# A change to a kernel

A Trainium2 kernel in raw Bass. Each change is traced through the code before it is run; then its result is given, and at the end why.

## The inputs

From the reference program:

~~~python
kernel_name = 'mk_decoder_postln_d1_seqx_r4_4b4b1f'
~~~

The reference program's inputs, by name, type and shape:

~~~text
x: float32 [4, 512, 512]
ctx_1024: float32 [4, 512, 256]
L0_attn_Wq: float32 [512, 512]
L0_attn_Wk: float32 [512, 512]
L0_attn_Wv: float32 [512, 512]
L0_attn_Wo: float32 [512, 512]
L0_xattn_Wq: float32 [128, 256]
L0_xattn_bq: float32 [128]
L0_xattn_Wk: float32 [128, 256]
L0_xattn_bk: float32 [128]
L0_ffn_gate_w: float32 [8, 512]
L0_ffn_W: float32 [512, 512]
L0_ffn_atoms: float32 [64, 4096]
L0_ffn_expert_atom_weights: float32 [8, 64]
L0_ffn_importance: float32 [8, 4096]
L0_ffn_mask_idx: int32 [4096]
~~~

## The kernel

This version passes the check below. Parts that the changes do not touch are left out, as marked.

~~~python
from contextlib import ExitStack
import concourse.bass as bass
from concourse import mybir
P = 128
B, T, D = 4, 512, 512
HEADS, DK = 32, 16
KC = D // P
TILES = T // P
ROUNDS = 2 * B
HR = HEADS // 2
FR = HR * DK
GROUPS = HR // 4
BLOCKS = 2 * TILES - 1
COLS = T + T - P
SLOTS = 8
C, DX = 256, 128
CC = C // P
E, ATOMS, NS = 8, 64, 4096
CHUNKS = NS // P
EG = 4
TOK = B * T
TT = TOK // P
J = 2 * TOK // P + E - 1
ZERO_COLS, ZERO_REP = 256, 16
ZERO_DMAS = D * D * E // (P * ZERO_COLS * ZERO_REP)
NEG = -1e30
EPS = 1e-5
# ... lines 28 to 31 left out
ALU = mybir.AluOpType
ACT = mybir.ActivationFunctionType
AX = mybir.AxisListType
Q_PART = (0, 0, 0, 1, 1, 2)
K_PART = (0, 1, 2, 0, 1, 0)
NP_ = len(Q_PART)
ROWS = NP_ * DK
MROWS = ROWS + 3
class Common:
    def __init__(self, nc, ctx):
        sb = lambda name, shape, dt: ctx.enter_context(nc.sbuf_tensor(name, shape, dt))
        self.id_f = sb("id_f", [P, P], F32)
        self.zeros = sb("zeros", [P, ZERO_COLS], F32)
def attention_plan():
    s_items = [(0, a) for a in range(HR // 4)] + [(i, a) for i in range(1, TILES) for a in range(HR // 2)]
    def project(kinds, r):
        return [(k, r, n) for k in kinds for n in range(TILES if k == "proj_v" else 2)]
    def spread(steps, among):
        out, done = [], 0
        for n, item in enumerate(among):
            out.append(item)
            until = len(steps) * (n + 1) // len(among)
            out += steps[done:until]
            done = until
        return out
    plan = [("split_x", 0)] + project(("proj_q", "proj_k", "proj_v"), 0)
    plan += spread(project(("proj_q", "proj_k", "proj_v"), 1), [("score_max", 0, *s) for s in s_items])
    plan.append(("max_t", 0))
    groups = 0
    for r in range(ROUNDS):
        ahead = []
        if r + 2 < ROUNDS:
            ahead = project(("proj_q", "proj_k"), r + 2)
            if r % 2 == 0:
                plan.append(("split_x", r // 2 + 1))
        if r == 0:
            ahead.insert(1, ("entry_w", 0))
        for n in range(2 if 1 <= r <= CHUNKS // EG // 2 else 0):
            ahead.insert(3 * n + 1, ("entry_v", groups))
            ahead.insert(3 * n + 3, ("entry_s", groups))
            groups += 1
        put = 0
        maxima, done = ([("score_max", r + 1, *s) for s in s_items] if r + 1 < ROUNDS else []), 0
        first, last = 2, HR - 2
        for n in range(HR):
            plan.append(("score_exp", r, n))
            until = len(maxima) * min(max(n + 1 - first, 0), last - first) // (last - first)
            plan += maxima[done:until]
            done = until
            until = len(ahead) * (n + 1) // HR
            plan += ahead[put:until]
            put = until
            if n >= 5 and n % 4 == 1:
                plan.append(("pv", r, n // 4 - 1))
            if n >= 7 and n % 4 == 3:
                plan.append(("o_t", r, n // 4 - 1))
            if n == HR - 2 and r + 1 < ROUNDS:
                plan.append(("max_t", r + 1))
        tail = project(("proj_v",), r + 2) if r + 2 < ROUNDS else []
        plan += tail[0:0] + [("pv", r, GROUPS - 1)] + tail[0:1] + [("o_t", r, GROUPS - 1)] + tail[1:]
    return plan
def attention(nc, c, x_t, wq_t, wk_t, wv_t, parts_dram, o_dram, idx_row, idx_col, atoms, eaw, imp_t, s_dram):
    plan = attention_plan()
    general = [s for s in plan if s[0] in ("proj_q", "proj_k", "proj_v", "max_t", "o_t", "entry_w", "entry_v", "entry_s")]
    bank_of = {s: (n % 2, n // 2) for n, s in enumerate(general)}
    s_order = {s: n for n, s in enumerate(s for s in plan if s[0] == "score_max")}
    p_order = {s: n for n, s in enumerate(s for s in plan if s[0] in ("proj_q", "proj_k"))}
    with ExitStack() as ctx:
        sb = lambda name, shape, dt: ctx.enter_context(nc.sbuf_tensor(name, shape, dt))
        sem = lambda name: ctx.enter_context(nc.semaphore(name))
        x_raw = sb("x_raw", [P, KC, T], F32)
        x_hi = sb("x_hi", [P, KC, T], F32R)
        x_lo = sb("x_lo", [P, KC, T], F32R)
        w_hi = sb("w_hi", [P, 3, KC, D], F32R)
        w_lo = sb("w_lo", [P, 3, KC, D], F32R)
        q_st = sb("q_st", [P, 2, HR, T], BF16)
        k_st = sb("k_st", [P, 2, HR, T], BF16)
        v_sb = sb("v_sb", [P, 2, TILES, HR, DK + 1], F32)
        probs = sb("probs", [P, SLOTS, COLS], F32)
        w_raw = probs[:, 0:7, :].rearrange("p s c -> p (s c)")[:, 0:3 * KC * D].rearrange("p (w k n) -> p w k n", w=3, k=KC)
        parts = sb("parts", [P, 2, 3, T], BF16)
        rest = sb("rest", [P, T], F32)
        o_sb = sb("o_sb", [P, T], F32)
        o_n = sb("o_n", [P, 2, TILES, FR], F32)
        r_den = sb("r_den", [P, 2, TILES, 4], F32)
        n_max = sb("n_max", [P, HR, TILES], F32)
        masked = sb("masked", [P, 2, T], BF16)
        m_rest = sb("m_rest", [TILES * HR, P], F32)
        m_part = sb("m_part", [TILES * HR, 3, P], BF16)
        mask = sb("mask", [P, 2, P], BF16)
        mask_e = sb("mask_e", [P, 2, P], BF16)
        id_b = sb("id_b", [P, P], BF16)
        row_i = sb("row_i", [P, EG * P], I32)
        col_i, col_f = sb("col_i", [P, CHUNKS], I32), sb("col_f", [P, CHUNKS], F32)
        same = sb("same", [P, EG, P], F32)
        after = sb("after", [P, P], BF16)
        earlier = sb("earlier", [P, P], BF16)
        atom_sb = sb("atom_sb", [ATOMS, EG * P], F32)
        imp = sb("imp", [P, CHUNKS, E], F32)
        ew, ew_t = sb("ew", [E, ATOMS], F32), sb("ew_t", [ATOMS, E], F32)
        st = sb("st", [E, 4], F32)
        value = sb("value", [P, EG, E], F32)
        e_value = sb("e_value", [P, CHUNKS, E], F32)
        e_index = sb("e_index", [P, CHUNKS], I32)
        dup = sb("dup", [P, CHUNKS], F32)
        place_i, high_i = sb("place_i", [P, CHUNKS], I32), sb("high_i", [P, CHUNKS], I32)
        place, spare_i, spare = sb("place", [P, CHUNKS], F32), sb("spare_i", [P, CHUNKS], I32), sb("spare", [P, CHUNKS], F32)
        ps_g = [ctx.enter_context(nc.psum_tensor(f"ps_g{i}", [P, T], F32)) for i in range(2)]
        ps_s = [ctx.enter_context(nc.psum_tensor(f"ps_s{i}", [P, T], F32)) for i in range(2)]
        ps_e = [ctx.enter_context(nc.psum_tensor(f"ps_e{i}", [P, T], F32)) for i in range(3)]
        ps_o = ctx.enter_context(nc.psum_tensor("ps_o", [P, T], F32))
        w_loaded = [sem(f"w_loaded{i}") for i in range(3)]
        w_hi_done, w_lo_done = sem("w_hi_done"), sem("w_lo_done")
        x_loaded, x_hi_done, x_lo_done = sem("x_loaded"), sem("x_hi_done"), sem("x_lo_done")
        const_done, fill_done, o_cleared = sem("const_done"), sem("fill_done"), sem("o_cleared")
        g_full = [sem(f"g_full{i}") for i in range(2)]
        g_free = [sem(f"g_free{i}") for i in range(2)]
        part1_done, rest_done, part2_done, part3_done = sem("part1_done"), sem("rest_done"), sem("part2_done"), sem("part3_done")
        part_stored = [sem(f"part_stored{i}") for i in range(2)]
        q_stacked = [sem(f"q_stacked{i}") for i in range(2)]
        k_stacked = [sem(f"k_stacked{i}") for i in range(2)]
        m_stacked = [sem(f"m_stacked{i}") for i in range(2)]
        s_full, s_max_done = sem("s_full"), sem("s_max_done")
        m_step, e_full, exp_done = sem("m_step"), sem("e_full"), sem("exp_done")
        pv_done, o_copied, den_done, norm_done = (
            sem("pv_done"), sem("o_copied"), sem("den_done"), sem("norm_done"))
        o_stored = [sem(f"o_stored{i}") for i in range(2)]
        eaw_in, imp_in, col_in, row_in, atoms_in = sem("eaw_in"), sem("imp_in"), sem("col_in"), sem("row_in"), sem("atoms_in")
        eaw_max, eaw_exp, imp_exp, soft_done = sem("eaw_max"), sem("eaw_exp"), sem("imp_exp"), sem("soft_done")
        entry_link, same_done, dup_done, entry_ready = sem("entry_link"), sem("same_done"), sem("dup_done"), sem("entry_ready")
        zeroed, entry_added = sem("zeroed"), sem("entry_added")
        block = ctx.enter_context(nc.Block())
        def wait_full(eng, step):
            bank, nth = bank_of[step]
            eng.wait_ge(g_full[bank], nth + 1)
            return ps_g[bank]
        def wait_free(eng, step):
            bank, nth = bank_of[step]
            eng.wait_ge(g_free[bank], nth + 1)
        @block.sync
        def _(sp):
            def load_stacks(r):
                if r >= 2:
                    sp.wait_ge(e_full, 2 * HR * (r - 1))
                for i in range(2):
                    sp.wait_ge(part_stored[i], 16 * 2 * (r + 1))
                for src, repeat, first in ((0, 3, 0), (1, 2, 3), (2, 1, 5)):
                    rows = slice(first * DK, (first + repeat) * DK)
                    sp.dma_start(k_st[rows, r % 2], parts_dram[1, r, 0:repeat].rearrange("a (d h) t -> (a d) h t", d=DK)
                                 ).then_inc(k_stacked[r % 2], 16)
                    sp.dma_start(q_st[rows, r % 2], parts_dram[0, r, src].rearrange("(d h) t -> d h t", d=DK).unsqueeze(0)
                                 .broadcast_to([repeat, DK, HR, T])).then_inc(q_stacked[r % 2], 16)
            def load_entries(g):
                if g:
                    sp.wait_ge(same_done, g)
                sp.dma_start(row_i[:], idx_row[g * EG * P:(g + 1) * EG * P].partition_broadcast(P)).then_inc(row_in, 16)
                if g:
                    wait_full(sp, ("entry_v", g - 1))
                sp.dma_start(atom_sb[:], atoms[:, g * EG * P:(g + 1) * EG * P]).then_inc(atoms_in, 16)
            for i, w in enumerate((wq_t, wk_t, wv_t)):
                sp.dma_start(w_raw[:, i], w.rearrange("(k p) n -> p k n", p=P)).then_inc(w_loaded[i], 16)
                if i == 0:
# ... lines 194 to 198 left out
            for step in plan:
                kind, r = step[:2]
                if kind == "split_x" and r + 1 < B:
                    sp.wait_ge(x_hi_done, r + 1)
                    sp.wait_ge(x_lo_done, r + 1)
                    sp.dma_start(x_raw[:], x_t[r + 1].rearrange("(k p) t -> p k t", p=P)).then_inc(x_loaded, 16)
                if kind in ("proj_q", "proj_k"):
                    no, which = p_order[step], int(kind == "proj_k")
                    sp.wait_ge(part3_done, no + 1)
                    sp.dma_start(parts_dram[which, r, :, step[2] * P:(step[2] + 1) * P].rearrange("a p t -> p a t"),
                                 parts[:, no % 2]).then_inc(part_stored[no % 2], 16)
                    if r < 2 and which and step[2]:
                        load_stacks(r)
                if kind == "max_t":
                    sp.wait_ge(m_step, 4 * (r + 1))
                    if r >= 2:
                        sp.wait_ge(e_full, 2 * HR * (r - 1))
                    for n in range(3):
                        sp.dma_start(q_st[ROWS + n:ROWS + n + 1, r % 2].rearrange("o h (i t) -> o (h i) t", i=TILES),
                                     m_part[:, n]
                                     ).then_inc(m_stacked[r % 2], 16)
                    if r == 0:
# ... lines 221 to 224 left out
                        sp.dma_start(s_dram[D * D:].rearrange("(p b) e -> p (b e)", p=P), c.zeros[:, 0:CHUNKS * E]).then_inc(zeroed, 16)
                if kind == "entry_v" and r + 1 < CHUNKS // EG:
                    load_entries(r + 1)
                if kind == "pv" and step[2] == GROUPS - 1 and r + 2 < ROUNDS:
                    load_stacks(r + 2)
                if kind == "o_t" and step[2] == GROUPS - 1:
                    sp.wait_ge(norm_done, GROUPS * (r + 1))
                    sp.dma_start(o_dram[r // 2, :, (r % 2) * FR:(r % 2 + 1) * FR].rearrange("(i p) f -> p i f", p=P),
# ... lines 233 to 237 left out
        def _(pool):
            pool.memset(c.id_f[:], 0.0).then_inc(fill_done, 1)
            pool.memset(mask[:], 0.0).then_inc(fill_done, 1)
            pool.memset(after[:], 1.0).then_inc(fill_done, 1)
            pool.memset(mask_e[:], 0.0).then_inc(fill_done, 1)
            pool.wait_ge(fill_done, 4)
            pool.affine_select(out=c.id_f[:], in_=c.id_f[:], compare_op=ALU.not_equal, fill=1.0, base=0,
                               pattern=[[-1, P]], channel_multiplier=1).then_inc(const_done, 1)
            pool.affine_select(out=mask[:, 0], in_=mask[:, 0], compare_op=ALU.is_ge, fill=NEG, base=0,
                               pattern=[[1, P]], channel_multiplier=-1).then_inc(const_done, 1)
            pool.affine_select(out=mask[:, 1], in_=mask[:, 1], compare_op=ALU.is_ge, fill=NEG, base=0,
                               pattern=[[-1, P]], channel_multiplier=1).then_inc(const_done, 1)
            pool.affine_select(out=mask_e[:, 0], in_=mask_e[:, 0], compare_op=ALU.is_ge, fill=NEG, base=0,
                               pattern=[[1, P]], channel_multiplier=-1).then_inc(const_done, 1)
            pool.affine_select(out=mask_e[:, 1], in_=mask_e[:, 1], compare_op=ALU.is_ge, fill=NEG, base=0,
                               pattern=[[-1, P]], channel_multiplier=1).then_inc(const_done, 1)
            pool.affine_select(out=after[:], in_=after[:], compare_op=ALU.is_ge, fill=0.0, base=-1,
                               pattern=[[-1, P]], channel_multiplier=1).then_inc(const_done, 1)
            pool.memset(c.zeros[:], 0.0).then_inc(const_done, 1)
            pool.iota(spare_i[:], pattern=[[P, CHUNKS]], base=D * D, channel_multiplier=1).then_inc(const_done, 1)
            pool.memset(v_sb[:, :, :, :, DK:DK + 1], 1.0).then_inc(const_done, 1)
            pool.wait_ge(const_done, 9)
            pool.memset(k_st[ROWS:P], 1.0).then_inc(const_done, 1)
            pool.wait_ge(const_done, 10)
            pool.tensor_copy(id_b[:], c.id_f[:]).then_inc(const_done, 1)
            chunk = 0
            for step in plan:
                kind, r = step[:2]
                if kind == "score_exp":
                    if r >= 2 and chunk < CHUNKS and step[2] % 2:
                        if chunk == 0:
                            pool.wait_ge(zeroed, 16 * (ZERO_DMAS + 1))
                        else:
                            pool.wait_ge(entry_added, 16 * chunk)
                        pool.wait_ge(entry_ready, chunk // EG + 1)
                        pool.indirect_dma_start(out=s_dram, out_offset=bass.IndirectOffsetOnAxis(ap=e_index[:, chunk:chunk + 1], axis=0),
                                                in_=e_value[:, chunk], in_offset=None, compute_op=ALU.add).then_inc(entry_added, 16)
                        chunk += 1
                if kind == "split_x" and r:
                    pool.wait_ge(x_hi_done, r + 1)
                    for k in range(KC):
# ... lines 279 to 281 left out
        def _(act):
# ... lines 283 to 288 left out
            for step in plan:
                kind, r = step[:2]
                if kind == "split_x" and r:
                    act.wait_ge(x_loaded, 16 * (r + 1))
                    wait_full(act, ("proj_v", 2 * r - 1, TILES - 1))
                    act.activation(x_hi[:], x_raw[:], ACT.Copy).then_inc(x_hi_done, 1)
                if kind in ("proj_q", "proj_k"):
                    no, scale = p_order[step], DK ** -0.5 if kind == "proj_q" else 1.0
                    ps = wait_full(act, step)
                    if no >= 2:
                        act.wait_ge(part_stored[no % 2], 16 * (no // 2))
                    act.activation(parts[:, no % 2, 0], ps[:], ACT.Copy, scale=scale).then_inc(part1_done, 1)
                if kind == "proj_v":
                    ps = wait_full(act, step)
                    if r == 0 and step[2] == 0:
                        act.wait_ge(const_done, 11)
                    act.activation(v_sb[:, r % 2, step[2], :, 0:DK], ps[:, 0:FR].rearrange("p (h d) -> p h d", d=DK),
                                   ACT.Copy).then_inc(g_free[bank_of[step][0]], 1)
                if kind == "max_t" and r == 0:
                    act.wait_ge(eaw_max, 1)
                    act.activation(ew[:], ew[:], ACT.Exp, bias=st[:, 0:1], accum_out=st[:, 1:2]).then_inc(eaw_exp, 1)
                    act.wait_ge(imp_in, 16)
                    act.activation(imp[:], imp[:], ACT.Exp, scale=-1.0).then_inc(imp_exp, 1)
                if kind == "score_exp":
                    head = HR * r + step[2]
                    if head == 0:
                        act.wait_ge(w_lo_done, 3)
                    if head >= SLOTS:
                        act.wait_ge(pv_done, (head - SLOTS) // 4 + 1)
                    for half, (c0, c1) in enumerate(((0, T), (T, COLS))):
                        e = 2 * head + half
                        act.wait_ge(e_full, e + 1)
                        act.activation(probs[:, head % SLOTS, c0:c1], ps_e[e % 3][:, 0:c1 - c0], ACT.Exp).then_inc(exp_done, 1)
                if kind == "pv":
                    g = GROUPS * r + step[2]
                    act.wait_ge(pv_done, g + 1)
                    if g >= 1:
                        wait_full(act, ("o_t", (g - 1) // GROUPS, (g - 1) % GROUPS))
                    act.activation(o_sb[:], ps_o[:], ACT.Copy).then_inc(o_copied, 1)
        @block.vector
        def _(dve):
            links = [0]
            def link(ins):
                links[0] += 1
                ins.then_inc(entry_link, 1)
                dve.wait_ge(entry_link, links[0])
            dve.memset(ps_o[:], 0.0).then_inc(o_cleared, 1)
            for i in range(3):
                dve.wait_ge(w_hi_done, i + 1)
                dve.tensor_tensor(w_lo[:, i], w_raw[:, i], w_hi[:, i].bitcast(F32), ALU.subtract).then_inc(w_lo_done, 1)
                if i == 0:
                    dve.wait_ge(x_hi_done, 1)
                    dve.tensor_tensor(x_lo[:], x_raw[:], x_hi[:].bitcast(F32), ALU.subtract).then_inc(x_lo_done, 1)
            for step in plan:
                kind, r = step[:2]
                if kind in ("proj_q", "proj_k"):
                    no, scale = p_order[step], DK ** -0.5 if kind == "proj_q" else 1.0
                    slot = no % 2
                    ps = ps_g[bank_of[step][0]]
                    dve.wait_ge(part1_done, no + 1)
                    if no:
                        dve.wait_ge(part3_done, no)
                    dve.scalar_tensor_tensor(out=rest[:], in0=ps[:], scalar=scale, in1=parts[:, slot, 0],
                                             op0=ALU.mult, op1=ALU.subtract).then_inc(g_free[bank_of[step][0]], 1)
                    wait_free(dve, step)
                    dve.tensor_copy(parts[:, slot, 1], rest[:]).then_inc(part2_done, 1)
                    dve.wait_ge(part2_done, no + 1)
                    dve.tensor_tensor(parts[:, slot, 2], rest[:], parts[:, slot, 1], ALU.subtract).then_inc(part3_done, 1)
                if kind == "score_max":
                    s, (i, a) = s_order[step], step[2:]
                    per = 4 if i == 0 else 2
                    width = T // per
                    if s == 0:
                        dve.wait_ge(const_done, 11)
                    dve.wait_ge(s_full, s + 1)
                    if s and (i, a) == (0, 0):
                        wait_full(dve, ("max_t", r - 1))
                    if s >= 2:
                        dve.wait_ge(s_max_done, s - 1)
                    for n in range(per):
                        h = per * a + n
                        last = dve.tensor_tensor_reduce(
                            out=masked[:, s % 2, n * width:(n + 1) * width], in0=ps_s[s % 2][:, n * width:(n + 1) * width],
                            in1=mask[:].rearrange("p w k -> p (w k)")[:, 2 * P - width:], scale=-1.0, scalar=-NEG,
                            op0=ALU.add, op1=ALU.min, accum_out=n_max[:, h, i:i + 1])
                    last.then_inc(s_max_done, 1)
                if kind == "max_t":
                    ps, (bank, nth) = wait_full(dve, step), bank_of[step]
                    if r:
                        dve.wait_ge(m_stacked[(r - 1) % 2], 48 * ((r - 1) // 2 + 1))
                    n = TILES * HR
                    dve.tensor_copy(m_part[:, 0], ps[0:n, 0:P]).then_inc(m_step, 1)
                    dve.wait_ge(m_step, 4 * r + 1)
# ... lines 382 to 386 left out
                    if r == 0:
                        dve.wait_ge(eaw_in, 16)
                        dve.tensor_reduce(st[:, 0:1], ew[:], AX.X, ALU.max, negate=True).then_inc(eaw_max, 1)
                if kind == "entry_w":
                    dve.wait_ge(eaw_exp, 1)
                    link(dve.reciprocal(st[:, 2:3], st[:, 1:2]))
# ... lines 393 to 399 left out
                    link(dve.tensor_scalar(high_i[:], col_i[:], D.bit_length() - 1, None, ALU.logical_shift_right))
                    link(dve.tensor_copy(place[:], high_i[:]))
                    link(dve.tensor_copy(spare[:], place_i[:]))
                    link(dve.tensor_tensor(place[:], place[:], spare[:], ALU.add))
                    link(dve.tensor_copy(spare[:], spare_i[:]))
                    link(dve.tensor_tensor(spare[:], spare[:], place[:], ALU.subtract))
                    ps = wait_full(dve, step)
                    dve.tensor_copy(ew_t[:], ps[0:ATOMS, 0:E]).then_inc(g_free[bank_of[step][0]], 1)
                if kind == "entry_v":
                    dve.wait_ge(row_in, 16 * (r + 1))
                    if r:
                        wait_full(dve, ("entry_s", r - 1))
                    dve.tensor_tensor(same[:], row_i[:].rearrange("p (c s) -> p c s", s=P),
                                      col_f[:, EG * r:EG * (r + 1)].unsqueeze(2).broadcast_to([P, EG, P]), ALU.is_equal).then_inc(same_done, 1)
# ... lines 414 to 417 left out
                    for n in range(EG):
                        if EG * r + n:
                            dve.wait_ge(dup_done, EG * r + n)
                        dve.tensor_tensor_reduce(out=earlier[:], in0=same[:, n], in1=after[:], scale=1.0, scalar=0.0, op0=ALU.mult,
                                                 op1=ALU.max, accum_out=dup[:, EG * r + n:EG * r + n + 1]).then_inc(dup_done, 1)
                if kind == "entry_s":
                    own = slice(EG * r, EG * (r + 1))
                    ps = wait_full(dve, step)
# ... lines 426 to 428 left out
                    wait_free(dve, step)
                    dve.tensor_tensor(e_index[:, own], dup[:, own], place[:, own], ALU.add).then_inc(entry_ready, 1)
                if kind == "o_t":
                    g = GROUPS * r + step[2]
                    ps, (bank, nth) = wait_full(dve, step), bank_of[step]
                    heads = ps[:].rearrange("p (i h c) -> p i h c", i=TILES, h=4)
                    dve.reciprocal(r_den[:, g % 2], heads[:, :, :, DK]).then_inc(den_done, 1)
                    if r >= 2 and step[2] == 0:
                        dve.wait_ge(o_stored[r % 2], 16 * (r // 2))
                    dve.wait_ge(den_done, g + 1)
                    for i in range(TILES):
                        last = dve.tensor_tensor(
                            o_n[:, r % 2, i, step[2] * 64:(step[2] + 1) * 64].rearrange("p (h d) -> p h d", h=4),
                            heads[:, i, :, 0:DK], r_den[:, g % 2, i].unsqueeze(2).broadcast_to([P, 4, DK]), ALU.mult)
                        if i == TILES - 1:
                            last.then_inc(norm_done, 1)
                    dve.wait_ge(norm_done, g + 1)
                    dve.sem_inc(g_free[bank], 1)
        @block.tensor
        def _(pe):
            def take_bank(step):
                bank, nth = bank_of[step]
                if nth:
                    pe.wait_ge(g_free[bank], nth)
                return ps_g[bank], g_full[bank]
            pe.wait_ge(const_done, 11)
            for step in plan:
                kind, r = step[:2]
                if kind in ("proj_q", "proj_k", "proj_v"):
                    w = ("proj_q", "proj_k", "proj_v").index(kind)
                    pe.wait_ge(w_lo_done, w + 1)
                    pe.wait_ge(x_lo_done, r // 2 + 1)
                    ps, full = take_bank(step)
                    terms = [(a, b, k) for a, b in ((0, 0), (0, 1), (1, 0)) for k in range(KC)]
                    for n, (a, b, k) in enumerate(terms):
                        wt, xt = (w_hi, w_lo)[a], (x_hi, x_lo)[b]
                        f0 = (r % 2) * FR
                        if kind == "proj_v":
                            mm = pe.matmul(ps[:, 0:FR], xt[:, k, step[2] * P:(step[2] + 1) * P], wt[:, w, k, f0:f0 + FR],
                                           start=n == 0, stop=n == len(terms) - 1)
                        else:
                            f0 += step[2] * P
                            mm = pe.matmul(ps[:], wt[:, w, k, f0:f0 + P], xt[:, k], start=n == 0, stop=n == len(terms) - 1)
                    mm.then_inc(full, 1)
                if kind == "score_max":
                    s, (i, a) = s_order[step], step[2:]
                    if (i, a) == (0, 0):
                        pe.wait_ge(q_stacked[r % 2], 16 * 3 * (r // 2 + 1))
                        pe.wait_ge(k_stacked[r % 2], 16 * 3 * (r // 2 + 1))
                    if s >= 2:
                        pe.wait_ge(s_max_done, s - 1)
                    ps, per = ps_s[s % 2], 4 if i == 0 else 2
                    width = T // per
                    for n in range(per):
                        h = per * a + n
                        mm = pe.matmul(ps[:, n * width:(n + 1) * width], q_st[0:ROWS, r % 2, h, i * P:(i + 1) * P],
                                       k_st[0:ROWS, r % 2, h, (i + 1) * P - width:(i + 1) * P], start=True, stop=True)
                    mm.then_inc(s_full, 1)
                if kind == "max_t":
                    ps, full = take_bank(step)
                    pe.wait_ge(s_max_done, (r + 1) * len(s_order) // ROUNDS)
                    pe.transpose(ps[0:TILES * HR, 0:P], n_max[:].rearrange("p h i -> p (h i)"), c.id_f[:]).then_inc(full, 1)
                if kind == "score_exp":
                    h = step[2]
                    if h == 0:
                        pe.wait_ge(m_stacked[r % 2], 48 * (r // 2 + 1))
                    for half in range(2):
                        e = 2 * (HR * r + h) + half
                        if e >= 3:
                            pe.wait_ge(exp_done, e - 2)
                        for j in (2 * half, 2 * half + 1):
                            c0, width = 2 * P * (j % 2), min(2 * P, T - j * P)
                            mm = pe.matmul(ps_e[e % 3][:, c0:c0 + width], k_st[0:MROWS, r % 2, h, j * P:(j + 1) * P],
                                           q_st[0:MROWS, r % 2, h, j * P:j * P + width], start=j % 2 == 0, stop=False,
                                           skip_group_check=True)
                        c1 = c0 + width
                        right = mask_e[:].rearrange("p w q -> p (w q)")
                        if c1 == T:
                            right = right.unsqueeze(1).broadcast_to([P, 2, 2 * P])
                            mm = pe.matmul(ps_e[e % 3][:].rearrange("p (a w) -> p a w", a=2), id_b[:], right, start=False, stop=True, skip_group_check=True)
                        else:
                            for a0, width in ((0, 2 * P), (2 * P, P)):
                                mm = pe.matmul(ps_e[e % 3][:, a0:a0 + width], id_b[:], right[:, 0:width], start=False,
                                               stop=True, skip_group_check=True)
                        mm.then_inc(e_full, 1)
                if kind == "entry_w":
                    ps, full = take_bank(step)
                    pe.wait_ge(soft_done, 1)
                    pe.transpose(ps[0:ATOMS, 0:E], ew[:], c.id_f[0:E, 0:E]).then_inc(full, 1)
                if kind == "entry_v":
                    ps, full = take_bank(step)
                    pe.wait_ge(atoms_in, 16 * (r + 1))
                    if r == 0:
                        wait_free(pe, ("entry_w", 0))
                    for n in range(EG):
                        mm = pe.matmul(ps[:, n * E:(n + 1) * E], atom_sb[:, n * P:(n + 1) * P], ew_t[:], start=True, stop=True)
                    mm.then_inc(full, 1)
                if kind == "entry_s":
                    ps, full = take_bank(step)
                    pe.wait_ge(same_done, r + 1)
                    wait_free(pe, ("entry_v", r))
                    for n in range(EG):
                        mm = pe.matmul(ps[:, n * E:(n + 1) * E], same[:, n], value[:, n], start=True, stop=True)
                    mm.then_inc(full, 1)
                if kind == "pv":
                    g = GROUPS * r + step[2]
                    pe.wait_ge(exp_done, 8 * (g + 1))
                    if g == 0:
                        pe.wait_ge(o_cleared, 1)
                    if g:
                        pe.wait_ge(o_copied, g)
                    for j in range(TILES):
                        width = min(2 * P, T - j * P)
                        for n in range(4):
                            h = 4 * step[2] + n
                            mm = pe.matmul(ps_o[32 * n:32 * n + DK + 1, j * P:j * P + width], v_sb[:, r % 2, j, h],
                                           probs[:, (HR * r + h) % SLOTS, 2 * P * j:2 * P * j + width],
                                           start=j == 0, stop=True, skip_group_check=True)
                    mm.then_inc(pv_done, 1)
                if kind == "o_t":
                    g = GROUPS * r + step[2]
                    ps, full = take_bank(step)
                    pe.wait_ge(o_copied, g + 1)
                    for i in range(TILES):
                        mm = pe.transpose(ps[:, i * P:(i + 1) * P], o_sb[:, i * P:(i + 1) * P], c.id_f[:])
                    mm.then_inc(full, 1)
def cross_plan():
    def maps(b):
        return [("qx", b), ("kx", b)] + rows("energy", b) + turned("a_t", b)
    def turned(kind, b):
        return [(kind, b, k) for k in range(KC)]
    def rows(kind, b):
        return [(kind, b, i) for i in range(TILES)]
    plan = maps(0) + turned("o_t", 0) + rows("o_proj", 0)
    for b in range(B):
        more = b + 1 < B
# ... lines 565 to 567 left out
        if more:
            plan += turned("o_t", b + 1) + rows("o_proj", b + 1)
        plan += turned("x2_t", b) + [("logit", b)] + rows("x2_w", b) + [("logit_t", b)]
    return plan
def cross(nc, c, x, o_dram, ctx_t, wxq_t, wxk_t, bxq, bxk, wo_t, w_t, gate_t, x2_dram, base, logits):
    plan = cross_plan()
    bank_of = {s: (n % 8, n // 8) for n, s in enumerate(plan)}
    turns = [s[:2] for s in plan if s[0] in ("o_t", "x1_t", "x2_t") and s[2] == 0]
    turn_no = {s: n for n, s in enumerate(turns)}
    lo_no = {s: n for n, s in enumerate(s for s in plan if s[0] in ("qx", "kx"))}
    en_no = {s: n for n, s in enumerate(s for s in plan if s[0] == "energy")}
    with ExitStack() as ctx:
        sb = lambda name, shape, dt: ctx.enter_context(nc.sbuf_tensor(name, shape, dt))
        sem = lambda name: ctx.enter_context(nc.semaphore(name))
# ... lines 582 to 602 left out
        ps = [ctx.enter_context(nc.psum_tensor(f"ps_c{i}", [P, T], F32)) for i in range(8)]
# ... lines 604 to 617 left out
        block = ctx.enter_context(nc.Block())
        norms = [s[:2] for s in plan if s[0] in ("o_proj", "mix") and s[2] == 0]
        norm_no = {s: n for n, s in enumerate(norms)}
        frees, count = {}, [0] * 8
        for step in plan:
# ... lines 623 to 626 left out
        def _(sp):
# ... lines 628 to 640 left out
            for step in plan:
                kind, b = step[:2]
                if kind == "kx" and b + 1 < B:
                    sp.wait_ge(c_lo_done, b + 1)
                    sp.dma_start(c_raw[:], ctx_t[b + 1].rearrange("(k p) t -> p k t", p=P)).then_inc(c_in, 16)
# ... lines 646 to 648 left out
                if kind == "o_proj" and step[2] == TILES - 1 and b + 2 < B:
                    sp.wait_ge(t_lo_done, KC * (turn_no[("o_t", b)] + 1))
                    sp.dma_start(on_sb[:, b % 2], o_dram[b + 2].rearrange("(i p) f -> p i f", p=P)).then_inc(on_in[b % 2], 16)
                if kind == "x2_w" and step[2] == TILES - 1 and b + 2 < B:
# ... lines 653 to 674 left out
            def weights(n, src, hi, loaded, count):
                act.wait_ge(loaded, count)
                act.activation(hi, src, ACT.Copy).then_inc(w_hi_done, 1)
# ... lines 678 to 727 left out
        def _(dve):
            def low(src, hi, lo):
                dve.tensor_tensor(lo, src, hi.bitcast(F32), ALU.subtract).then_inc(w_lo_done, 1)
            def scale_map(step):
                n, i = en_no[step], step[2]
                dve.wait_ge(free[bank_of[step][0]], frees[step])
                dve.reciprocal(a_inv[:, i:i + 1], a_sum[:, i:i + 1]).then_inc(inv_done, 1)
                dve.wait_ge(inv_done, n + 1)
                dve.tensor_scalar(e_sb[:, i], e_sb[:, i], a_inv[:, i:i + 1], None, ALU.mult).then_inc(map_done, 1)
# ... lines 737 to 744 left out
            for at, step in enumerate(plan):
# ... lines 746 to 752 left out
                if kind == "energy":
                    n, i = en_no[step], step[2]
                    dve.wait_ge(full[bank], nth + 1)
                    dve.tensor_reduce(n_mx[:, i:i + 1], ps[bank][:], AX.X, ALU.max, negate=True).then_inc(mx_done, 1)
                    if i:
                        scale_map(plan[at - 1])
# ... lines 759 to 787 left out
                if kind == "logit_t":
                    dve.wait_ge(full[bank], nth + 1)
                    dve.tensor_scalar(logits[:, TILES * b:TILES * (b + 1)], ps[bank][:].rearrange("p (i m) -> p i m", m=P)[:, :, 0:E],
                                      50.0, -50.0, ALU.min, ALU.max).then_inc(logit_done, 1)
        @block.tensor
        def _(pe):
# ... lines 794 to 806 left out
            for n, step in enumerate(plan):
# ... lines 808 to 825 left out
                if kind in ("o_t", "x1_t", "x2_t", "a_t"):
                    k = step[2]
                    if k == 0:
# ... lines 829 to 832 left out
                        else:
                            pe.wait_ge(norm_done, TILES * (norm_no[("o_proj" if kind == "x1_t" else "mix", b)] + 1))
                    src = e_sb[:] if kind == "a_t" else (on_sb if kind == "o_t" else x_sb)[:, b % 2]
                    for i in range(TILES):
# ... lines 837 to 860 left out
def experts(nc, c, s_dram, x2_dram, y_dram, base, logits, out):
    with ExitStack() as ctx:
        sb = lambda name, shape, dt: ctx.enter_context(nc.sbuf_tensor(name, shape, dt))
        sem = lambda name: ctx.enter_context(nc.semaphore(name))
        XG, Y, HALF = 4, 3, D // 2
# ... lines 866 to 874 left out
        before, ones = sb("before", [P, P], F32), sb("ones", [P, P], F32)
# ... lines 876 to 893 left out
        ps = [ctx.enter_context(nc.psum_tensor(f"ps_x{i}", [P, T], F32)) for i in range(8)]
        PS_T, PS_Y = ps[0:3], ps[3:6]
# ... lines 896 to 926 left out
        def _(pool):
            def norm_scale(pool, i):
                pool.wait_ge(var_done, i + 1)
                pool.tensor_tensor(rstd[:, i:i + 1], var_e[:, i:i + 1], m_half[:], ALU.pow).then_inc(rstd_done, 1)
# ... lines 931 to 946 left out
            for i in range(Y):
                pool.wait_ge(y_stored[i], 16 * len(range(i, J, Y)))
            for i in range(TT):
                for n in range(2):
# ... lines 951 to 960 left out
            def copy_y(act, j):
                act.wait_ge(y_full, j + 1)
                if j >= Y:
                    act.wait_ge(y_stored[j % Y], 16 * (j // Y))
                act.activation(y_sb[:, j % Y], PS_Y[j % 3][:], ACT.Copy).then_inc(y_copied, 1)
# ... lines 966 to 984 left out
            def norm_shift(dve, i):
                dve.wait_ge(rstd_done, i + 1)
                dve.scalar_tensor_tensor(out=shift[:, i:i + 1], in0=mv[:, i, 0:1], scalar=-1.0, in1=rstd[:, i:i + 1],
                                         op0=ALU.mult, op1=ALU.mult).then_inc(shift_done, 1)
            n = [0]
            def link(ins):
                n[0] += 1
                ins.then_inc(route, 1)
                dve.wait_ge(route, n[0])
            def low_s(k):
                dve.wait_ge(s_hi_done, k + 1)
                part = (slice(None), k // 2, slice(None), slice((k % 2) * HALF, (k % 2 + 1) * HALF))
                dve.tensor_tensor(s_lo[part], s_raw[:].rearrange("p (r e) -> p e r", e=E), s_hi[part].bitcast(F32),
                                  ALU.subtract).then_inc(s_lo_done, 1)
# ... lines 999 to 1085 left out
            def turn(j):
                pe.wait_ge(x_gathered[j % XG], 16 * (j // XG + 1))
                if j >= 3:
                    pe.wait_ge(l_lo_done, j - 2)
                for k in range(KC):
                    mm = pe.transpose(PS_T[j % 3][:, k * P:(k + 1) * P], xg[:, j % XG, k * P:(k + 1) * P], c.id_f[:])
                mm.then_inc(t_full, 1)
# ... lines 1093 to 1107 left out
def decoder_layer(nc, a, out):
    dram = lambda name, shape, dt: nc.dram_tensor(name, shape, dt, kind="Internal").ap()
# ... lines 1110 to 1114 left out
    with ExitStack() as ctx:
# ... lines 1116 to 1118 left out
        base = ctx.enter_context(nc.sbuf_tensor("base", [P, TT, D], F32))
        logits = ctx.enter_context(nc.sbuf_tensor("logits", [P, TT, E], F32))
# ... lines 1121 to 1123 left out
def kernel(x, ctx_1024, L0_attn_Wq, L0_attn_Wk, L0_attn_Wv, L0_attn_Wo, L0_xattn_Wq, L0_xattn_bq, L0_xattn_Wk,
# ... lines 1125 to 1143 left out
    a = {k: nc.dram_tensor(f"in_{k}", v.shape, mybir.dt.from_np(v.dtype), kind="ExternalInput").ap() for k, v in arrays.items()}
    out = nc.dram_tensor("out", [TOK, D], F32, kind="ExternalOutput").ap()
# ... lines 1146 to 1149 left out
~~~

## The check

Each version is built for the chip and then run in the instruction-level simulator with its race detector on. The run must end, and the outputs must be finite and agree with the reference within bounds. A version can fail by a data race, a semaphore race, a deadlock, NaN or inf, wrong values, a read of memory that it has not written, or a refusal by the build. The simulator fills memory that was never written with NaN and refuses most reads of bytes that still belong to an earlier tile.

## Change 1, to the kernel above

~~~diff
--- before.py
+++ after.py
@@ -54,8 +54,8 @@
             out += steps[done:until]
             done = until
         return out
-    plan = [("split_x", 0)] + project(("proj_q", "proj_k", "proj_v"), 0)
-    plan += spread(project(("proj_q", "proj_k", "proj_v"), 1), [("score_max", 0, *s) for s in s_items])
+    plan = [("split_x", 0)] + project(("proj_q", "proj_k", "proj_v"), 0) + project(("proj_q",), 1)
+    plan += spread(project(("proj_k", "proj_v"), 1), [("score_max", 0, *s) for s in s_items])
     plan.append(("max_t", 0))
     groups = 0
     for r in range(ROUNDS):
@@ -72,13 +72,14 @@
             groups += 1
         put = 0
         maxima, done = ([("score_max", r + 1, *s) for s in s_items] if r + 1 < ROUNDS else []), 0
-        first, last = 2, HR - 2
+        first, last = 4, HR - 2
+        start = 3 if r % 2 == 0 else 0
         for n in range(HR):
             plan.append(("score_exp", r, n))
             until = len(maxima) * min(max(n + 1 - first, 0), last - first) // (last - first)
             plan += maxima[done:until]
             done = until
-            until = len(ahead) * (n + 1) // HR
+            until = len(ahead) * max(n + 1 - start, 0) // (HR - start)
             plan += ahead[put:until]
             put = until
             if n >= 5 and n % 4 == 1:
@@ -90,11 +91,21 @@
         tail = project(("proj_v",), r + 2) if r + 2 < ROUNDS else []
         plan += tail[0:0] + [("pv", r, GROUPS - 1)] + tail[0:1] + [("o_t", r, GROUPS - 1)] + tail[1:]
     return plan
+def later(plan, kinds, others, by):
+    out = []
+    for at, step in enumerate(plan):
+        place = at
+        if step[0] in kinds:
+            sharing = [n for n in range(at + 1, len(plan)) if plan[n][0] in kinds + others][:2]
+            place = min(at + by, sharing[1] - 1 if len(sharing) == 2 else len(plan))
+        out.append((place, at, step))
+    return [step for *_, step in sorted(out)]
 def attention(nc, c, x_t, wq_t, wk_t, wv_t, parts_dram, o_dram, idx_row, idx_col, atoms, eaw, imp_t, s_dram):
     plan = attention_plan()
     general = [s for s in plan if s[0] in ("proj_q", "proj_k", "proj_v", "max_t", "o_t", "entry_w", "entry_v", "entry_s")]
     bank_of = {s: (n % 2, n // 2) for n, s in enumerate(general)}
     s_order = {s: n for n, s in enumerate(s for s in plan if s[0] == "score_max")}
+    vector_plan = later(plan, ("proj_q", "proj_k", "o_t", "entry_v", "entry_s"), ("proj_v", "max_t", "entry_w"), 4)
     p_order = {s: n for n, s in enumerate(s for s in plan if s[0] in ("proj_q", "proj_k"))}
     with ExitStack() as ctx:
         sb = lambda name, shape, dt: ctx.enter_context(nc.sbuf_tensor(name, shape, dt))
@@ -143,7 +154,7 @@
         w_loaded = [sem(f"w_loaded{i}") for i in range(3)]
         w_hi_done, w_lo_done = sem("w_hi_done"), sem("w_lo_done")
         x_loaded, x_hi_done, x_lo_done = sem("x_loaded"), sem("x_hi_done"), sem("x_lo_done")
-        const_done, fill_done, o_cleared = sem("const_done"), sem("fill_done"), sem("o_cleared")
+        const_done, ones_done, fill_done, o_cleared = sem("const_done"), sem("ones_done"), sem("fill_done"), sem("o_cleared")
         g_full = [sem(f"g_full{i}") for i in range(2)]
         g_free = [sem(f"g_free{i}") for i in range(2)]
         part1_done, rest_done, part2_done, part3_done = sem("part1_done"), sem("rest_done"), sem("part2_done"), sem("part3_done")
@@ -253,13 +264,13 @@
                                pattern=[[-1, P]], channel_multiplier=1).then_inc(const_done, 1)
             pool.affine_select(out=after[:], in_=after[:], compare_op=ALU.is_ge, fill=0.0, base=-1,
                                pattern=[[-1, P]], channel_multiplier=1).then_inc(const_done, 1)
+            pool.wait_ge(const_done, 6)
             pool.memset(c.zeros[:], 0.0).then_inc(const_done, 1)
             pool.iota(spare_i[:], pattern=[[P, CHUNKS]], base=D * D, channel_multiplier=1).then_inc(const_done, 1)
             pool.memset(v_sb[:, :, :, :, DK:DK + 1], 1.0).then_inc(const_done, 1)
-            pool.wait_ge(const_done, 9)
-            pool.memset(k_st[ROWS:P], 1.0).then_inc(const_done, 1)
+            pool.tensor_copy(id_b[:], c.id_f[:]).then_inc(const_done, 1)
             pool.wait_ge(const_done, 10)
-            pool.tensor_copy(id_b[:], c.id_f[:]).then_inc(const_done, 1)
+            pool.memset(k_st[ROWS:P], 1.0).then_inc(ones_done, 1)
             chunk = 0
             for step in plan:
                 kind, r = step[:2]
@@ -301,7 +312,7 @@
                 if kind == "proj_v":
                     ps = wait_full(act, step)
                     if r == 0 and step[2] == 0:
-                        act.wait_ge(const_done, 11)
+                        act.wait_ge(const_done, 10)
                     act.activation(v_sb[:, r % 2, step[2], :, 0:DK], ps[:, 0:FR].rearrange("p (h d) -> p h d", d=DK),
                                    ACT.Copy).then_inc(g_free[bank_of[step][0]], 1)
                 if kind == "max_t" and r == 0:
@@ -339,7 +350,7 @@
                 if i == 0:
                     dve.wait_ge(x_hi_done, 1)
                     dve.tensor_tensor(x_lo[:], x_raw[:], x_hi[:].bitcast(F32), ALU.subtract).then_inc(x_lo_done, 1)
-            for step in plan:
+            for step in vector_plan:
                 kind, r = step[:2]
                 if kind in ("proj_q", "proj_k"):
                     no, scale = p_order[step], DK ** -0.5 if kind == "proj_q" else 1.0
@@ -359,7 +370,7 @@
                     per = 4 if i == 0 else 2
                     width = T // per
                     if s == 0:
-                        dve.wait_ge(const_done, 11)
+                        dve.wait_ge(const_done, 10)
                     dve.wait_ge(s_full, s + 1)
                     if s and (i, a) == (0, 0):
                         wait_full(dve, ("max_t", r - 1))
@@ -451,7 +462,7 @@
                 if nth:
                     pe.wait_ge(g_free[bank], nth)
                 return ps_g[bank], g_full[bank]
-            pe.wait_ge(const_done, 11)
+            pe.wait_ge(const_done, 10)
             for step in plan:
                 kind, r = step[:2]
                 if kind in ("proj_q", "proj_k", "proj_v"):
@@ -490,6 +501,8 @@
                     pe.transpose(ps[0:TILES * HR, 0:P], n_max[:].rearrange("p h i -> p (h i)"), c.id_f[:]).then_inc(full, 1)
                 if kind == "score_exp":
                     h = step[2]
+                    if r == 0 and h == 0:
+                        pe.wait_ge(ones_done, 1)
                     if h == 0:
                         pe.wait_ge(m_stacked[r % 2], 48 * (r // 2 + 1))
                     for half in range(2):
~~~

### Trace

1. Hunks in order.
- Plan head: both `proj_q` of round 1 move ahead of the `score_max` of round 0; touches `bank_of`, `g_full`, `g_free`.
- `first` becomes 4; `start` delays `ahead` by three heads in even rounds.
- `later` and `vector_plan`: a reordered list for the Vector stream; touches `ps_g`, `g_free`, `s_max_done`.
- New semaphore `ones_done`.
- GpSimd constants: a wait at 6, the `id_b` copy moved up, the `k_st[ROWS:P]` memset signals `ones_done`.
- Waits on `const_done` in ScalarE, VectorE and TensorE go from 11 to 10.
- TensorE waits `ones_done` before the first `score_exp`.

2. Constants. Six `affine_select` raise `const_done` to 6, and `pool.wait_ge(const_done, 6)` covers the `c.id_f` write before `pool.tensor_copy(id_b[:], c.id_f[:])`. Zeros, iota, `v_sb` ones and the `id_b` copy give 10. Nothing else increments it, so 10 means all ten. Rows 96 to 127 of `k_st` (`ROWS` = 96) are read only by `k_st[0:MROWS, ...]` in `score_exp`, behind `ones_done`; `score_max` and `load_stacks` touch rows 0 to 95. Are the zero-fill DMA and the `spare_i` read still ordered? The fill follows `sp.wait_ge(m_step, 4)`, which follows VectorE's wait at 10 in `score_max` s = 0, and `entry_w` stands later in that stream. Lines 221 to 224 and 393 to 399 are left out.

3. What `later` does. A moved step at index `at` gets `place = min(at + 4, sharing[1] - 1)`, where `sharing[1]` is the second following general step, the next user of the same bank. With equal place the smaller `at` sorts first, so the step lands before the unmoved step at that index, never after index `at + 3`. An unmoved step's place is its index, so the moved step precedes a `max_t` or `entry_w` that reuses its bank. For two moved steps A before B, `at + 4` and `sharing[1]` both grow, so their order holds; the counts on `part3_done`, `den_done`, `dup_done` and `norm_done` stay in sequence.

4. Can a moved step pass an unmoved Vector step? Yes, `score_max`, and `max_t` or `entry_w` when it is `sharing[0]`. A passed `score_max` waits on `s_full`, from a TensorE step before `sharing[1]`. TensorE first needs the moved step's `g_free` at `sharing[1]`. A cycle needs an indirect path from the delayed Vector work to a TensorE step within the next three places.

5. Path through the stacks, round 0. Indices: 0 `split_x`, 1 and 2 q0, 3 and 4 k0, 5 to 8 v0, 9 and 10 q1, then `score_max` (0,0,0) at 11, which needs `k_stacked[0]`, from `part3_done` 4. Step 4 has sharing 5, 6 and place 5; it sorts far ahead of 11. The first maximum needs nothing from q1.

6. Round 1 stacks. There are 4 + 24 = 28 maxima and six spread steps, placed after items n = 4, 9, 13, 18, 23, 27. The step k(1,1) follows item 9, and `load_stacks(1)` waits `part_stored[i]` at 64: eight stores, four per slot, met after `no` = 7. It waits `e_full` only for r ≥ 2. The first consumer is `score_max` of round 1, much later.

7. Path through `o_sb`. ScalarE's `pv` waits `wait_full` of the previous `o_t`, which is TensorE's increment, so the delay on VectorE does not reach it. SyncE's `o_t` at group 3 waits `norm_done`. In the tail, `pv`(r,3), v(r+2,0), `o_t`(r,3), v(r+2,1), v(r+2,2): `o_t` has place `at + 1` and passes no Vector work.

8. `max_t`(r+1) follows n = 14. For even r, `until = len * (n - 2) // 13`. Round 0 has five steps, q0, `entry_w`, q1, k0, k1, placed at n = 5, 8, 10, 13, 15. Round 2 has eight, at n = 4, 6, 7, 9, 11, 12, 14, 15. There the list reads q0, V, q1, S, V, k0, S, k1 after the inserts at 1, 3, 4 and 6. So at n = 14 `entry_s` stands directly before `max_t`(3), which is `sharing[0]`, followed by `score_exp` 15 and k1 as `sharing[1]`. With S at index a: place min(a+4, a+2) = a+2, so VectorE runs `max_t` before S. The banks differ. `max_t` on VectorE needs TensorE's transpose, whose `take_bank` waits on the step two general steps back (k0 or an `o_t`), placed at most at a, and `s_max_done`. TensorE's S needs `same_done` and the `g_free` of V, both earlier on VectorE. No cycle forms, and `m_stacked[(r-1)%2]` was met long before.

9. Does V reach TensorE's `entry_s` in time? Round 2: V at n = 6, q1 at n = 7, `o_t`(2,0) at n = 7, S at n = 9. V precedes all. The second V at n = 11 is followed by maxima and `o_t`(2,1), then k0, then S. Odd rounds use `8 * (n+1) // 16`: steps at n = 1, 3, ..., 15; S at 7 is followed by `o_t`, V at 9, k0 at 11, S at 13. The tight case is V with S as `sharing[0]`: q1 or k0 always lies between them, so S is at earliest `sharing[1]` and V sorts ahead of it. SyncE's `load_entries` waits `same_done`, which only delays.

10. GpSimd coupling. `entry_ready` for group g gates scatter chunks 4g onward, on odd heads from round 2, and blocks GpSimd's `split_x` work behind it. Round 2 consumes groups 0 and 1, made in round 1; round 5 consumes 6 and 7, made in round 4. The last S of an even round is done by place a+2, ahead of the next round.

11. `split_x` and `start`. `split_x`(r/2+1) stays at the head of even rounds and waits on `("proj_v", r + 1, 3)` before writing `x_hi`. For `split_x` 1 that is v(1,3), after item 27, and TensorE's matmuls complete in program order, as the Trainium skill, "PSUM — Partial Sum Buffer", states, so all earlier readers are covered. Lines 279 to 281 are left out.

12. Stacks for later rounds. `load_stacks(r+2)` at `pv`(r,3) waits `part_stored` at 32(r+3); SyncE issues those stores earlier in plan order, after `part3_done`. The step k(r+2,1) at n = 15 is followed by `o_t`(r,2) and v(r+2,0); it moves at most to the slot of `pv`, passing nothing that waits on SyncE. With `first` = 4 the maxima run over n = 4 to 13, `28 * 10 // 10` = 28, all before `max_t`. The wait `wait_full(dve, ("max_t", r - 1))` still guards `n_max`.

13. ScalarE against delayed stores. At `no` it waits `part_stored[no % 2]` for `no - 2`, whose Vector step sorts before the index of `no`, since `no` is at earliest `sharing[1]`. Maxima passed on the way depend on TensorE steps before `no`, and those need only ScalarE steps before `no`. Are the `g_free` counts ambiguous? Each bank is refilled only after `pe.wait_ge(g_free[bank], nth)`, so one increment per use stays in order.

14. Weighing. No certain fault was found. The riskiest new order is `max_t` ahead of `entry_s` on VectorE, closed by `sharing[1] - 1`; the riskiest access is the read of the ones rows, closed by `pe.wait_ge(ones_done, 1)`. The forecast is a pass.

Verdict before the run: it passes the check (chance of passing: 80 in 100).

### Result

The version failed with a data race.

~~~text
RaceCondition: Serialization hazard (Pool instruction with Q7 core 0 writing SBUF partitions 96-111 then Pool instruction with Q7 core 6 writing SBUF partitions 96-111): the earlier instruction is Pool instruction #20 and engine Pool is only synchronized with Pool instructions through #19 when the current instruction issues; two Q7 cores both reading, or both writing, the same 16 SBUF partitions at the same time can corrupt data and hang the Pool engine (seen on trn2 hardware). Make the Pool engine wait for the earlier instruction's completion before it issues the current one.
Earlier instruction:
I-323 :  PL Memset wait:S[const_done]>=10 out=[dt.bfloat16@k_st_set+1572864:[[16384, 32], [1, 16384]]] mode=Const constant=16256  update:S[ones_done]++1
Current instruction:
I-325 :  PL TensorTensor wait:S[x_hi_done]>=2 out=[dt.float32r@x_lo_set:[[2048, 128], [1, 512]]] in=[dt.float32@x_raw_set:[[2048, 128], [1, 512]], dt.float32@x_hi_set:[[2048, 128], [1, 512]]] op=AluOpType.subtract 
~~~

## Trying a fix

The message pairs I-323, the Memset of `k_st[ROWS:P]` (32 rows from partition 96), with I-325, the subtract into `x_lo` for `split_x` 1, over partitions 0 to 127. Q7 cores count from an operand's start partition, so partitions 96-111 belong to core 0 in the first and core 6 in the second. I-325 waits only `x_hi_done` at 2; Pool waits nowhere on `ones_done`. Formerly the memset raised `const_done` and `pool.wait_ge(const_done, 10)` preceded the `id_b` copy. The change moved that copy ahead and removed the wait behind the memset. TensorE's wait on `ones_done` does not order Pool. A repair can make Pool wait on `ones_done` before its next compute instruction. Directly behind the memset covers every later one. The other printed Pool compute operands of `attention` start at partition 0.

~~~diff
--- before.py
+++ after.py
@@ -272,4 +272,5 @@
             pool.wait_ge(const_done, 10)
             pool.memset(k_st[ROWS:P], 1.0).then_inc(ones_done, 1)
+            pool.wait_ge(ones_done, 1)
             chunk = 0
             for step in plan:
~~~

The memset is the only instruction that raises `ones_done`, so a wait at 1 makes it complete before any `split_x` subtract is issued on Pool. The memset itself needs only `const_done` at 10, all raised earlier on Pool, so no cycle can form, and no count elsewhere changes. The remaining risk is a second fault in the reordered `vector_plan` or in left-out lines, hidden because the run stopped at `split_x` 1. A pass is expected. Chance of passing: 88 in 100.

The patched version passed the check.

The pass confirms the cause: one wait closed the hazard, and no second fault showed in the simulated run; the patched version was not run on a chip. It is a cure, since Pool really waits for the memset before it goes on. All of the change is kept, and only the overlap of this memset with later Pool instructions is given up. The wait would also do just ahead of the first `split_x` subtract on Pool.

## Why change 1 failed

The deciding rule comes from the message: two Q7 cores must not both read, or both write, the same 16 partitions unsynchronised; here both write, in different tensors. The subtract stands in left-out lines; its operands and its wait are known from the message. The Trainium skill, "GPSIMD Engine Reference", agrees that consecutive Pool instructions are no barrier between cores. Before the change, the wait directly behind the memset held every later GpSimd instruction.

The message says such an overlap can corrupt data and hang the Pool engine, seen on trn2; no run on a chip is shown here.

The trace in hindsight. Step 2 went wrong. It checked the memset only against other accesses to `k_st`: "Rows 96 to 127 of `k_st` ... are read only by `k_st[0:MROWS, ...]` in `score_exp`, behind `ones_done`". It assumed that ordering the TensorE reader was enough and never asked what follows the memset on GpSimd.

The printed kernel has a wait on `const_done` on both sides of this memset. Step 1 listed the moved copy and the new semaphore but did not record that the wait behind the memset was lost.

Steps 10 and 11 reached GpSimd's `split_x` work but examined only deadlock and `x_hi`. The plan order, `split_x` 1 ahead of the first `score_exp`, shows that the wait on `x_hi_done` carries no `ones_done`: ScalarE's part in it rests on projections that TensorE runs before its own wait on `ones_done`. Step 14's "closed by `pe.wait_ge(ones_done, 1)`" holds for the read only. The plan counts of steps 6, 8 and 9 recount correctly, and the patched version passes with that plan unchanged.

To carry over. When a change moves a GpSimd compute instruction, gives it a new semaphore or removes a wait behind it, count the Q7 cores from the start partition of each operand. Check that GpSimd itself still waits for its completion before any later GpSimd compute instruction in which a different core reads, or writes, the same 16 partitions that the earlier one reads, or writes, even in a different tensor.
